# A change to a kernel

A Trainium2 kernel in Tile for eight cores. Each change is traced through the code before it is run; then its result is given, and at the end why.

## The inputs

From the reference program:

~~~python
kernel_name = 'mk_macaron_d1_jaxref_r2_fcdcc5'
_drawn_inputs = setup_float32
def setup_float32(seed: int=0):
    np.random.seed(seed)
    _w = jnp.asarray
    def _L0_attn_setup():
        import jax, jax.numpy as jnp
        import numpy as np
        import math
        B, T, D, H = (2, 1024, 512, 16)
        DH = D // H
        def _rope_tensor(t, dh):
            pos = jnp.arange(t, dtype=jnp.float32)
            angles = pos[:, None] / 10000.0 ** (jnp.arange(0, dh, 2, dtype=jnp.float32) / dh)
            rope = jnp.stack([jnp.cos(angles), jnp.sin(angles)], axis=-1).reshape(t, dh)
            return rope
        def _rotate(x):
            return jnp.stack([-x[..., 1::2], x[..., 0::2]], axis=-1).reshape(x.shape)
        key = jax.random.key(0)
        k1, k2, k3 = jax.random.split(key, 3)
        x = jax.random.normal(k1, (B, T, D), dtype=jnp.float32)
        Wqkv = jax.random.normal(k2, (3 * D, D), dtype=jnp.float32) * 0.02
        bqkv = jnp.zeros((3 * D,), dtype=jnp.float32)
        Wproj = jax.random.normal(k3, (D, D), dtype=jnp.float32) * 0.02
        bproj = jnp.zeros((D,), dtype=jnp.float32)
        return {'x': x, 'Wqkv': Wqkv, 'bqkv': bqkv, 'Wproj': Wproj, 'bproj': bproj}
    _L0_attn_in = _L0_attn_setup()
    def _L0_ffn_setup():
        import jax, jax.numpy as jnp
        import numpy as np
        D_MODEL = 512
        M = 64
        INNER = 16
        key = jax.random.key(0)
        ks = jax.random.split(key, 9)
        def init(k, shape, fan_in):
            bound = 1.0 / np.sqrt(fan_in)
            return jax.random.uniform(k, shape, jnp.float32, -bound, bound)
        x = jax.random.normal(ks[0], (16, 2048, D_MODEL), dtype=jnp.float32)
        Win = init(ks[1], (D_MODEL, M), D_MODEL)
        bin_ = init(ks[2], (M,), D_MODEL)
        W1 = init(ks[3], (M, INNER), 1)
        b1 = init(ks[4], (M, INNER), 1)
        W2 = init(ks[5], (M, INNER), INNER)
        b2 = init(ks[6], (M,), INNER)
        Wout = init(ks[7], (M, D_MODEL), M)
        bout = init(ks[8], (D_MODEL,), M)
        return {'x': x, 'Win': Win, 'bin_': bin_, 'W1': W1, 'b1': b1, 'W2': W2, 'b2': b2, 'Wout': Wout, 'bout': bout}
    _L0_ffn_in = _L0_ffn_setup()
    _d = {'L0_attn_x': _L0_attn_in['x'], 'L0_attn_Wqkv': _L0_attn_in['Wqkv'], 'L0_attn_bqkv': _L0_attn_in['bqkv'], 'L0_attn_Wproj': _L0_attn_in['Wproj'], 'L0_attn_bproj': _L0_attn_in['bproj'], 'L0_ffn_Win': _L0_ffn_in['Win'], 'L0_ffn_bin_': _L0_ffn_in['bin_'], 'L0_ffn_W1': _L0_ffn_in['W1'], 'L0_ffn_b1': _L0_ffn_in['b1'], 'L0_ffn_W2': _L0_ffn_in['W2'], 'L0_ffn_b2': _L0_ffn_in['b2'], 'L0_ffn_Wout': _L0_ffn_in['Wout'], 'L0_ffn_bout': _L0_ffn_in['bout']}
    _x0 = _d['L0_attn_x']
    _d['L0_attn_x'] = jax.random.normal(jax.random.fold_in(jax.random.key(0), 1), (4, 2048, 512), dtype=_x0.dtype)
    del _x0
    return _d
def setup_float32(seed=0):
    import zlib
    import numpy as np
    out = dict(_drawn_inputs(seed))
    spreads = {'L0_attn_bqkv': (0.0, 0.1), 'L0_attn_bproj': (0.0, 0.1)}
    factors = {'L0_ffn_bin_': 8.0}
    for name, (base, spread) in spreads.items():
        noise = np.random.default_rng([zlib.crc32(name.encode()), seed]).standard_normal(out[name].shape)
        drawn = base * np.exp(spread * noise) if base else spread * noise
        out[name] = jnp.asarray(drawn.astype(out[name].dtype))
    for name, factor in factors.items():
        out[name] = (out[name] * factor).astype(out[name].dtype)
    return out
def setup_inputs():
    return {k: jnp.asarray(v).astype(jnp.bfloat16) for k, v in setup_float32(0).items()}
~~~

## The kernel

This version passes the check below. Parts that the changes do not touch are left out, as marked.

~~~python
import ml_dtypes
import numpy as np
from concourse import mybir
from concourse.libnrt import (
    TRN2_NUM_CORES_PER_NODE,
    PhysicalAddress,
    get_dma_mask_from_physical,
    logical_to_physical_core_id,
)
F32 = mybir.dt.float32
BF16 = mybir.dt.bfloat16
ACT = mybir.ActivationFunctionType
OP = mybir.AluOpType
POOL = mybir.EngineType.Pool
D = 512
H = 16
DH = 32
NG = 4
NQ = 4
CW = 256
LT = 1024
VW = 33
S_BUFS = 3
W_BUFS = 1
LOW = 2.0 ** -60
LEAD = 5
def input_shard_spec():
    return {"L0_attn_x": (("core_a", "core_b"), None, None)}
def _tables():
# ... lines 30 to 34 left out
    for r in range(2):
# ... lines 36 to 38 left out
        rope[r, :, 0] = np.tile(tab, (4, 1))
        rope[r, :, 1] = np.tile(1.0 - tab, (4, 1))
# ... lines 41 to 60 left out
def kernel(tc, ins, outs):
    nc = tc.nc
    ins = {k: v[tuple(slice(None) for _ in v.shape)] for k, v in ins.items()}
# ... lines 64 to 72 left out
    with ExitStack() as es:
        cp = es.enter_context(tc.sbuf_pool(name="cp", bufs=1))
        wp = es.enter_context(tc.sbuf_pool(name="wp", bufs=2))
# ... lines 76 to 78 left out
        krecv = [cp.tile([128, NG, CW], BF16, name=f"krecv{q}") for q in range(NQ)]
        vE = [cp.tile([128, 2, H * VW], BF16, name=f"vE{q}") for q in range(NQ)]
        vO = [cp.tile([128, 2, H * VW], BF16, name=f"vO{q}") for q in range(NQ)]
        recv = [
            nc.dram_tensor(f"recv{q}", [4, 512, D], BF16)[:, :, :] for q in range(NQ)
        ]
        shared = [t[:] for t in (*krecv, *vE, *vO)] + recv
        cc = es.enter_context(
            tc.collective(
                replica_groups=[list(range(8))], shared_outs=shared, sems=2 * NQ
            )
        )
        pid = nc.sync.partition_id()
        r = pid % 2
        const = cp.tile([128, 3, 128], BF16, name="const")
        ident, rotp, onesrow = const[:, 0, :], const[:, 1, :], const[:, 2, :]
        xv = x_in[0].rearrange("(n a w i) d -> w a i n d", n=2 * NQ, a=2, w=2, i=64)
        xall = cp.tile([128, NQ, 2, D], BF16, name="xall")
        xt = [xall[:, q] for q in range(NQ)]
        win = cp.tile([128, 4, 128], BF16, name="win")
        w1 = cp.tile([64, 16], BF16, name="w1")
        w2r = cp.tile([8, 128], BF16, name="w2r")
        brow = ep.tile([1, 1792], BF16, name="brow")
        exw = cp.tile([128, 8 * 128], BF16, name="exw")
        gw = cp.tile([128, 8, 128], BF16, name="gw")
        wout = cp.tile([128, D], BF16, name="wout")
        bprow = cp.tile([128, D], BF16, name="bprow")
        wq_sb = ep.tile([128, 12, D], BF16, name="wq_sb")
        wpr_sb = ep.tile([128, 4, D], BF16, name="wpr_sb")
        rope = cp.tile([128, 2, LT], BF16, name="rope")
        mask = cp.tile([128, 2, 64], BF16, name="mask")
        eps = cp.tile([128, 1], F32, name="eps")
        def load_x(lo, hi):
            for a in range(2):
                nc.sync.dma_start(
                    out=xall[64 * a : 64 * a + 64].rearrange("p q j d -> p (q j) d")[
                        :, 2 * lo : 2 * hi
                    ],
                    in_=xv[bass_ds(r, 1), a, :, 2 * lo : 2 * hi].rearrange(
                        "w i n d -> (w i) n d"
                    ),
                )
# ... lines 121 to 162 left out
        causal = cp.tile([128, 2, 512], BF16, name="causal")
# ... lines 164 to 179 left out
        early = [True]
        flip = [0]
        late = {}
        def bank(dt=F32):
            n = 512 if dt == F32 else 1024
            if not late:
                return ps_e.tile([128, n], dt, name="wk")[:]
            if early[0]:
                return late["s"].tile([128, 2 * n], dt, name="sc")[:, 0:n]
            return late["p"].tile([128, n], dt, name="wk")[:]
        def evac(dst, src):
            if early[0]:
                flip[0] += 1
            if early[0] and flip[0] % 2:
                nc.scalar.copy(dst, src)
            else:
                nc.vector.tensor_copy(dst, src)
        bias_f = cp.tile([128, 2], F32, name="bias_f")
        bias_s, bias_g = bias_f[:, 0:1], bias_f[:, 1:2]
        w2c = cp.tile([128, 8], BF16, name="w2c")
        bqk = cp.tile([128, 2, NG], F32, name="bqk")
        bv = cp.tile([128, H, DH], BF16, name="bv")
        wt = cp.tile([128, 3, 4, D], BF16, name="wt")
        wpt = cp.tile([128, 4, D], BF16, name="wpt")
        def small_weights():
# ... lines 205 to 211 left out
            w2p = ps_e.tile([128, 1024], BF16, name="wk")
# ... lines 213 to 268 left out
        def transpose_wproj():
            for kd in range(4):
                p = bank(BF16)
                for k in range(4):
                    nc.tensor.transpose(
                        p[:, 128 * k : 128 * k + 128],
                        wpr_sb[:, k, 128 * kd : 128 * kd + 128],
                        ident,
                    )
                evac(wpt[:, kd, :], p[:, 0:512])
                yield True
        def stats(src):
            st = wp.tile([128, 2, 6], F32, name="st")
            mv = wp.tile([128, 2, 2], F32, name="mv")
            rs = wp.tile([128, 2], F32, name="rs")
            def tile(j):
                nc.vector.bn_stats(st[:, j], src[:, j])
                nc.vector.bn_aggr(mv[:, j], st[:, j])
            return tile, mv, rs
        def layernorm_t(src, xT, sts=None):
            if sts is None:
                sts = stats(src)
                sts[0](0)
                sts[0](1)
            _, mv, rs = sts
            yield False
            nc.scalar.activation(rs[:], mv[:, :, 1], ACT.Ln, bias=eps[:])
            nc.scalar.activation(rs[:], rs[:], ACT.Exp, scale=-0.5)
            yield False
            xh = wp.tile([128, 2, D], BF16, name="xh")
            for j in range(2):
                if early[0] and j:
                    nb = wp.tile([128, 1], F32, name="nb")
                    nc.vector.scalar_tensor_tensor(
                        nb[:], mv[:, j, 0:1], -1.0, rs[:, j : j + 1],
                        op0=OP.mult, op1=OP.mult,
                    )
                    nc.scalar.activation(
                        xh[:, j], src[:, j], ACT.Identity, bias=nb[:],
                        scale=rs[:, j : j + 1],
                    )
                else:
                    nc.vector.tensor_scalar(
                        xh[:, j], src[:, j], mv[:, j, 0:1], rs[:, j : j + 1],
                        op0=OP.subtract, op1=OP.mult,
                    )
            yield False
            yield from transposed(xh, xT)
        def transposed(xh, xT):
            p = None
            for j in range(2):
                if early[0] or j == 0:
                    p = bank(BF16)
                o = 0 if early[0] else 512 * j
                for kd in range(4):
                    nc.tensor.transpose(
                        p[:, o + 128 * kd : o + 128 * kd + 128],
                        xh[:, j, 128 * kd : 128 * kd + 128],
                        ident,
                    )
                if early[0]:
                    evac(
                        xT[:, :, 128 * j : 128 * j + 128],
                        p[:, 0:512].rearrange("p (k c) -> p k c", k=4),
                    )
            if not early[0]:
                nc.vector.tensor_copy(
                    xT[:].rearrange("p k (j c) -> p j k c", j=2),
                    p.rearrange("p (j k c) -> p j k c", j=2, k=4),
                )
            yield True
        def ffn(xT, res, dst, sts=None):
            p = bank()
            for kd in range(4):
                nc.tensor.matmul(
                    p[:, 0:CW], lhsT=win[:, kd, :], rhs=xT[:, kd, :],
                    start=kd == 0, stop=kd == 3,
                )
            sT = wp.tile([128, CW], BF16, name="sT")
            add_bias(sT[:], p[:, 0:CW], bias_s)
            yield True
            hT = wp.tile([128, 8, CW], BF16, name="hT")
            for k in range(0, 8, 2):
                p = bank()
                for e in range(2):
                    nc.tensor.matmul(
                        p[:, CW * e : CW * e + CW],
                        lhsT=exw[:, 128 * (k + e) : 128 * (k + e) + 128],
                        rhs=sT[:], start=True, stop=True,
                    )
                dsth = hT[:, k : k + 2, :]
                srch = p[:, 0:512].rearrange("p (e c) -> p e c", e=2)
                if early[0] and k % 4:
                    nc.scalar.activation(dsth, srch, ACT.Relu)
                else:
                    nc.vector.tensor_scalar(dsth, srch, 0.0, None, op0=OP.max)
                yield True
            p = bank()
            for k in range(8):
                nc.tensor.matmul(
                    p[:, 0:CW], lhsT=gw[:, k, :], rhs=hT[:, k, :],
                    start=k == 0, stop=k == 7,
                )
            gT = wp.tile([128, CW], BF16, name="gT")
            add_bias(gT[:], p[:, 0:CW], bias_g)
            yield True
            for j in range(2):
                p = bank()
                fold = early[0] and j == 1 and res.dtype == BF16
                nc.tensor.matmul(
                    p[:, 0:D], lhsT=gT[:, 128 * j : 128 * j + 128], rhs=wout[:],
                    start=True, stop=not fold,
                )
                if fold:
                    nc.tensor.matmul(
                        p[:, 0:D], lhsT=ident, rhs=res[:, j], start=False, stop=True
                    )
                    nc.scalar.copy(dst[:, j], p[:, 0:D])
                else:
                    nc.vector.tensor_tensor(dst[:, j], p[:, 0:D], res[:, j], op=OP.add)
                if sts is not None:
                    sts[0](j)
                yield True
        def add_bias(dst, src, bias):
            if early[0]:
                nc.scalar.activation(dst, src, ACT.Identity, bias=bias)
            else:
                nc.vector.tensor_scalar(dst, src, bias, None, op0=OP.add)
        x1 = [cp.tile([128, 2, D], F32, name=f"x1_{q}") for q in range(NQ)]
        qT = [cp.tile([128, NG, CW], BF16, name=f"qT{q}") for q in range(NQ)]
        kT = [cp.tile([128, NG, CW], BF16, name=f"kT{q}") for q in range(NQ)]
        vown = [cp.tile([128, 2, H, VW], BF16, name=f"vown{q}") for q in range(NQ)]
        kall = [cp.tile([128, NG, 4, 128], BF16, name=f"kall{q}") for q in range(NQ)]
        for q in range(NQ):
            nc.vector.memset(vown[q][:, :, :, 32:33], 1.0)
        def qk(q, xT, c, dstT):
            xT = xT() if callable(xT) else xT
            cs = slice(CW * q, CW * q + CW)
            for g0 in range(0, NG, 2):
                raw = wp.tile([128, 2, CW], BF16, name="raw")
# ... lines 409 to 423 left out
                t1 = wp.tile([128, 2, CW], BF16, name="t1")
# ... lines 425 to 434 left out
                t2 = wp.tile([128, 2, CW], BF16, name="t2")
# ... lines 436 to 443 left out
                )
        def vproj(q, xT):
            xT = xT() if callable(xT) else xT
            for j in range(2):
# ... lines 448 to 459 left out
        NODE = TRN2_NUM_CORES_PER_NODE
# ... lines 461 to 483 left out
        def kcopy(q, own):
            for a in range(2):
                dst = kall[q][:].rearrange("p g (j a) s -> p g j a s", a=2)[:, :, :, a]
                src = kT[q] if own else krecv[q]
                src = src[:].rearrange("p g (j a i) -> p g j a i", j=2, a=2)[:, :, :, a]
                lo = 64 * (a if own else 1 - a)
                nc.vector.tensor_copy(dst[:, :, :, lo : lo + 64], src)
        def arrive(q):
            cc.wait_inc(
                cc.sems[q], 48, acquire=[krecv[q][:], vE[q][:], vO[q][:]]
            )
            kcopy(q, False)
        SC = DH ** -0.5
        pidx = [0]
        def units(q):
            res = []
            for i in range(2 * q):
                res.append([(2 * i, 0, 256, 0), (2 * i + 1, 0, 256, 256)])
            m = 4 * q
            res.append([(m + 1, 64, 192, 0), (m, 0, 256, 192)])
            res.append([(m + 3, 192, 64, 0), (m + 2, 128, 128, 64)])
            return res
        ysb = {}
        rden = {}
        def vblock(m, h):
            t = vE if m % 2 == 0 else vO
            return t[m // 4][:, (m % 4) // 2, VW * h : VW * h + VW]
        def scores(q, g, u, piece):
            width = sum(s[2] for s in u)
            pt = ptile[pidx[0] % NP]
            pidx[0] += 1
            tiles = [late["s"].tile([128, 2, 512], F32, name="sc") for _ in range(2)]
            for m, c0, w, off in u:
                for h in range(4):
                    nc.tensor.matmul(
                        tiles[h // 2][:, h % 2, off : off + w],
                        lhsT=kall[m // 4][32 * h : 32 * h + 32, g, m % 4, :],
                        rhs=qT[q][32 * h : 32 * h + 32, g, c0 : c0 + w],
                        start=True, stop=True,
                    )
            piece()
            for pr in range(2):
                nc.scalar.activation(
                    pt[:, 2 * pr : 2 * pr + 2, 64 : 64 + width],
                    tiles[pr][:, :, 0:width], ACT.Exp, scale=SC,
                )
            if u[0][0] >= 4 * q:
                b = u[1][3]
                dia = pt[:, :, 64 : 64 + 2 * b].rearrange("p h (b c) -> p h b c", b=2)
                dia = dia[:, :, :, 0:64]
                nc.gpsimd.tensor_tensor(
                    dia, dia, mask[:].unsqueeze(1).broadcast_to([128, 4, 2, 64]),
                    op=OP.mult,
                )
            return pt
        accs = {}
        def values(q, g, ui, us, pt):
            u = us[ui]
            if ui == 0:
                accs[0] = late["a"].tile([128, 2, 4, VW], F32, name="acc")
                accs[1] = set()
            acc, first = accs[0], accs[1]
            n_last = {}
            for vi, v in enumerate(us):
                for si, (m, c0, w, off) in enumerate(v):
                    for tt in range(2):
                        if c0 < 128 * tt + 128:
                            n_last[tt] = (vi, si)
            for si, (m, c0, w, off) in enumerate(u):
                for tt in range(2):
                    lo = 128 * tt - c0
                    if lo + 128 <= 0:
                        continue
                    for h in range(4):
                        if lo >= 0:
                            st = pt[:, h, 64 + off + lo : 64 + off + lo + 128]
                        else:
                            st = pt[:, h, 0:128]
                        nc.tensor.matmul(
                            acc[:, tt, h, :], lhsT=st, rhs=vblock(m, 4 * g + h),
                            start=tt not in first, stop=n_last[tt] == (ui, si),
                            skip_group_check=True,
                        )
                    first.add(tt)
            if ui == len(us) - 1:
                rd = rden[q][:, g]
                nc.vector.reciprocal(rd, acc[:, :, :, 32:33])
                nc.vector.tensor_tensor(
                    ysb[q][:].rearrange("p t (h d) -> p t h d", h=H)[
                        :, :, 4 * g : 4 * g + 4, :
                    ],
                    acc[:, :, :, 0:32], rd.broadcast_to([128, 2, 4, 32]), op=OP.mult,
                )
        flag = {}
        def check(qs):
            n = 32 * len(qs)
            rd = rden_all[:, qs[0] : qs[-1] + 1].rearrange("p q g t h o -> p (q g t h o)")
            good = wp.tile([128, 96], F32, name="good")
            cnt = wp.tile([128, 1], F32, name="cnt")
            cntb = wp.tile([128, 1], BF16, name="cntb")
            nc.vector.tensor_scalar(good[:, 0:n], rd, LOW, None, op0=OP.is_ge)
            nc.vector.scalar_tensor_tensor(
                good[:, 0:n], rd, 1.0 / LOW, good[:, 0:n], op0=OP.is_le, op1=OP.mult
            )
            nc.vector.tensor_reduce(
                cnt[:], good[:, 0:n], axis=mybir.AxisListType.X, op=OP.add
            )
            nc.vector.tensor_copy(cntb[:], cnt[:])
            yield False
            p = bank()
            nc.tensor.matmul(
                p[0:1, 0:1], lhsT=cntb[:], rhs=vown[0][:, 0, 0, 32:33],
                start=True, stop=True,
            )
            flag[qs] = wp.tile([1, 1], mybir.dt.int32, name="flag")
            nc.vector.tensor_scalar(
                flag[qs][:], p[0:1, 0:1], -1.0, 128.0 * n, op0=OP.mult, op1=OP.add
            )
            yield True
        def exact_attention(q):
            prob, probT = (
                t[:].rearrange("p h c -> p (h c)")[:, 0:2048] for t in ptile[0:2]
            )
            nk = q + 1
            sc = late["s"].tile([128, 2, 512], F32, name="sc")
            wk = late["p"].tile([128, 1024], BF16, name="wk")
            acc = wk[:].bitcast(F32)[:, 0:VW]
            mx = wp.tile([128, NQ], F32, name="mx")
            nm = wp.tile([128, 1], F32, name="nm")
            def score(g, h, tt, c):
                s = sc[:, c % 2]
                nc.tensor.matmul(
                    s, lhsT=qT[q][32 * h : 32 * h + 32, g, 128 * tt : 128 * tt + 128],
                    rhs=kall[c][32 * h : 32 * h + 32, g].rearrange("p m c -> p (m c)"),
                    start=True, stop=True,
                )
                if c == q:
                    nc.vector.tensor_tensor(s, s, causal[:, tt], op=OP.add)
                return s
            for g in range(NG):
                for h in range(4):
                    for tt in range(2):
                        for c in range(nk):
                            nc.vector.tensor_reduce(
                                mx[:, c : c + 1], score(g, h, tt, c),
                                axis=mybir.AxisListType.X, op=OP.max,
                            )
                        nc.vector.tensor_reduce(
                            nm[:], mx[:, 0:nk], axis=mybir.AxisListType.X, op=OP.max
                        )
                        nc.vector.tensor_scalar(nm[:], nm[:], -SC, None, op0=OP.mult)
                        for c in range(nk):
                            nc.scalar.activation(
                                prob[:, 512 * c : 512 * c + 512], score(g, h, tt, c),
                                ACT.Exp, scale=SC, bias=nm[:],
                            )
                            for m in range(4):
                                nc.tensor.transpose(
                                    wk[:, 128 * m : 128 * m + 128],
                                    prob[:, 512 * c + 128 * m : 512 * c + 128 * m + 128],
                                    ident,
                                )
                            nc.vector.tensor_copy(
                                probT[:, 512 * c : 512 * c + 512], wk[:, 0:512]
                            )
                        for m in range(4 * nk):
                            nc.tensor.matmul(
                                acc, lhsT=probT[:, 128 * m : 128 * m + 128],
                                rhs=vblock(m, 4 * g + h), start=m == 0, stop=m == 4 * nk - 1,
                            )
                        nc.vector.reciprocal(nm[:], acc[:, 32:33])
                        o0 = DH * (4 * g + h)
                        nc.vector.tensor_scalar(
                            ysb[q][:, tt, o0 : o0 + DH], acc[:, 0:32], nm[:], None,
                            op0=OP.mult,
                        )
            for t in ptile[0:2]:
                nc.vector.memset(t[:, :, 0:64], 0.0)
        def finish(q):
            yT = wp.tile([128, 4, CW], BF16, name="yT")
            yield from transposed(ysb[q], yT)
            x2 = wp.tile([128, 2, D], F32, name="x2")
            sts = stats(x2)
            for j in range(2):
                p = bank()
                for kd in range(4):
                    nc.tensor.matmul(
                        p[:, 0:D], lhsT=yT[:, kd, 128 * j : 128 * j + 128],
                        rhs=wpt[:, kd, :], start=kd == 0, stop=False,
                    )
                nc.tensor.matmul(
                    p[:, 0:D], lhsT=onesrow, rhs=bprow[:], start=False, stop=True
                )
                nc.vector.tensor_tensor(x2[:, j], p[:, 0:D], x1[q][:, j], op=OP.add)
                sts[0](j)
                yield True
            xT = wp.tile([128, 4, CW], BF16, name="xT")
            yield from layernorm_t(x2, xT, sts)
            yield from ffn(xT, x2, ysb[q])
        def ship(qs):
            bad = nc.values_load(
                flag[qs][0:1, 0:1], engines=(ENG.PE, ENG.Activation, ENG.DVE),
                min_val=0, max_val=12288,
            )
            with tc.If(bad > 0):
                for q in qs:
                    exact_attention(q)
                    drain(finish(q))
            for q in qs:
                gather(q, ysb[q])
        ov = out.rearrange("b (q j a w i) d -> b w q a i j d", q=NQ, j=2, a=2, w=2, i=64)
        def gather(q, o):
            sem = cc.sems[NQ + q]
            for arm in tc.SwitchCoreId([POOL], n=4 * NODE):
                me = int(arm) % NODE
                first = arm.logical - arm.logical % 8
                rank = arm.logical % 8
                peer = logical_to_physical_core_id(first, arm.node_id_4, trn_type="TRN2") % NODE
                if rank:
                    pa = PhysicalAddress.from_phys(peer)
                    dst = recv[q][rank // 2].rearrange(
                        "(j a w i) d -> w a i j d", j=2, a=2, w=2
                    )[rank % 2]
                    for a in range(2):
                        cc.remote_dma(
                            dst[a], o[64 * a : 64 * a + 64], remote_sem=sem, pid=pa.pnc,
                            routing_id=pa.rid, dma_engine_mask=masks8(me, peer),
                        )
                else:
                    cc.wait_inc(sem, 7 * 16, acquire=[recv[q]])
            with tc.If(pid == 0):
                part = recv[q][0].rearrange("(j a w i) d -> w a i j d", j=2, a=2, w=2)[1]
                for a in range(2):
                    pa_ = slice(64 * a, 64 * a + 64)
                    nc.sync.dma_start(out=ov[0, 0, q, a], in_=o[pa_])
                nc.sync.dma_start(
                    out=out[1:4, 512 * q : 512 * q + 512, :], in_=recv[q][1:4]
                )
                for a in range(2):
                    nc.sync.dma_start(out=ov[0, 1, q, a], in_=part[a])
        def masks8(a, b):
            m, n = get_dma_mask_from_physical(a, b), 0
            for e in range(16):
                if m >> e & 1:
                    n += 1
                    if n > 8:
                        m &= ~(1 << e)
            return m
        rden_all = cp.tile([128, NQ, NG, 2, 4, 1], F32, name="rden")
        for q in range(NQ):
            ysb[q] = cp.tile([128, 2, D], BF16, name=f"ysb{q}")
            rden[q] = rden_all[:, q]
        x1T = {}
        def x1T_(q):
            return lambda: x1T[q]
        def prework_a(q):
            xT = wp.tile([128, 4, CW], BF16, name="xT")
            yield from layernorm_t(xt[q], xT)
            sts = stats(x1[q])
            yield from ffn(xT, xt[q], x1[q], sts)
            x1T[q] = wp.tile([128, 4, CW], BF16, name="x1T")
            yield from layernorm_t(x1[q], x1T[q], sts)
        def prework_k(q):
            yield from qk(q, x1T[q], 1, kT[q])
            yield from vproj(q, x1T[q])
            kcopy(q, True)
            send(q)
        def prework_q(q):
            yield from qk(q, x1T[q], 0, qT[q])
            if q:
                arrive(q)
        def drain(gen):
            for _ in gen:
                pass
        def prework(q):
            yield from prework_a(q)
            yield from prework_k(q)
            yield from prework_q(q)
        def chain(*gens):
            for gen in gens:
                yield from gen
        def together(*gens):
            gens = list(gens)
            while gens:
                for gen in list(gens):
                    try:
                        next(gen)
                    except StopIteration:
                        gens.remove(gen)
        ENG = mybir.EngineType
# ... lines 774 to 778 left out
        c0 = chain(prework_a(0), qk(0, x1T_(0), 1, kT[0]), vproj(0, x1T_(0)))
        c1 = prework_a(1)
        for k, _ in enumerate(c0):
# ... lines 782 to 794 left out
        early[0] = False
# ... lines 796 to 800 left out
        NP = 5
        ptile = [lp.tile([128, 4, 576], BF16, name=f"pt{k}") for k in range(NP)]
        for t in ptile:
            nc.gpsimd.memset(t[:, :, 0:64], 0.0)
        steps = []
        for q in range(NQ):
            us = units(q)
            for g in range(NG):
                for ui in range(len(us)):
                    steps.append((q, g, ui, us))
        pre = {q: prework(q) for q in range(2, NQ)}
        pre[1] = prework_q(1)
        queue = [pre[1], pre[2], pre[3]]
        def slot():
            for gen in list(queue):
                r = next(gen, None)
                if r is None:
                    queue.remove(gen)
                elif r:
                    return
        LAG = 2
        pts = []
        shipped = True
        arrive(0)
        for n, (q, g, ui, us) in enumerate(steps):
            if g == 0 and ui == 0:
                while q and pre[q] in queue:
                    slot()
            if not shipped and not queue:
                ship((0, 1, 2))
                shipped = True
            pts.append(scores(q, g, us[ui], slot))
            if n >= LAG:
                m = steps[n - LAG]
                values(*m, pts[n - LAG])
                if q < 2 and n % 2:
                    slot()
                if m[1] == NG - 1 and m[2] == len(m[3]) - 1:
                    if m[0] < NQ - 1:
                        queue.append(finish(m[0]))
                    if m[0] == NQ - 2:
                        queue.append(check((0, 1, 2)))
                        shipped = False
        for n in range(len(steps) - LAG, len(steps)):
            values(*steps[n], pts[n])
        early[0] = True
        while queue:
            slot()
        if not shipped:
            ship((0, 1, 2))
        drain(chain(check((3,)), finish(3)))
        ship((3,))
def bass_ds(start, size):
    import concourse.bass as bass
    return bass.ds(start, size)
~~~

## The check

Each version is built for the chip and then run in the instruction-level simulator with its race detector on. The run must end, and the outputs must be finite and agree with the reference within bounds. A version can fail by a data race, a semaphore race, a deadlock, NaN or inf, wrong values, a read of memory that it has not written, or a refusal by the build. The simulator fills memory that was never written with NaN and refuses most reads of bytes that still belong to an earlier tile. Tile gives a tile its slot at its first write; tiles of one tag take their slots in the order in which the code first writes them, while other ready work may be reordered; a deadlock over slots is found when the kernel is built.

## Change 1, to the kernel above

~~~diff
--- before.py
+++ after.py
@@ -85,7 +85,7 @@
         shared = [t[:] for t in (*krecv, *vE, *vO)] + recv
         cc = es.enter_context(
             tc.collective(
-                replica_groups=[list(range(8))], shared_outs=shared, sems=2 * NQ
+                replica_groups=[list(range(8))], shared_outs=shared, sems=2 * NQ + 1
             )
         )
         pid = nc.sync.partition_id()
@@ -285,7 +285,7 @@
                 nc.vector.bn_stats(st[:, j], src[:, j])
                 nc.vector.bn_aggr(mv[:, j], st[:, j])
             return tile, mv, rs
-        def layernorm_t(src, xT, sts=None):
+        def layernorm_t(src, xT, sts=None, js=(0, 1)):
             if sts is None:
                 sts = stats(src)
                 sts[0](0)
@@ -296,7 +296,7 @@
             nc.scalar.activation(rs[:], rs[:], ACT.Exp, scale=-0.5)
             yield False
             xh = wp.tile([128, 2, D], BF16, name="xh")
-            for j in range(2):
+            for j in js:
                 if early[0] and j:
                     nb = wp.tile([128, 1], F32, name="nb")
                     nc.vector.scalar_tensor_tensor(
@@ -313,13 +313,13 @@
                         op0=OP.subtract, op1=OP.mult,
                     )
             yield False
-            yield from transposed(xh, xT)
-        def transposed(xh, xT):
+            yield from transposed(xh, xT, js)
+        def transposed(xh, xT, js=(0, 1)):
             p = None
-            for j in range(2):
-                if early[0] or j == 0:
+            for j in js:
+                if early[0] or j == js[0]:
                     p = bank(BF16)
-                o = 0 if early[0] else 512 * j
+                o = 0 if early[0] else 512 * (j - js[0])
                 for kd in range(4):
                     nc.tensor.transpose(
                         p[:, o + 128 * kd : o + 128 * kd + 128],
@@ -332,33 +332,39 @@
                         p[:, 0:512].rearrange("p (k c) -> p k c", k=4),
                     )
             if not early[0]:
+                n = len(js)
                 nc.vector.tensor_copy(
-                    xT[:].rearrange("p k (j c) -> p j k c", j=2),
-                    p.rearrange("p (j k c) -> p j k c", j=2, k=4),
+                    xT[:, :, 128 * js[0] : 128 * js[0] + 128 * n].rearrange(
+                        "p k (j c) -> p j k c", j=n
+                    ),
+                    p[:, 0 : 512 * n].rearrange("p (j k c) -> p j k c", j=n, k=4),
                 )
             yield True
-        def ffn(xT, res, dst, sts=None):
+        def ffn(xT, res, dst, sts=None, js=(0, 1)):
+            w = 128 * len(js)
+            cs = slice(128 * js[0], 128 * js[0] + w)
             p = bank()
             for kd in range(4):
                 nc.tensor.matmul(
-                    p[:, 0:CW], lhsT=win[:, kd, :], rhs=xT[:, kd, :],
+                    p[:, 0:w], lhsT=win[:, kd, :], rhs=xT[:, kd, cs],
                     start=kd == 0, stop=kd == 3,
                 )
             sT = wp.tile([128, CW], BF16, name="sT")
-            add_bias(sT[:], p[:, 0:CW], bias_s)
+            add_bias(sT[:, cs], p[:, 0:w], bias_s)
             yield True
             hT = wp.tile([128, 8, CW], BF16, name="hT")
-            for k in range(0, 8, 2):
+            n = 512 // w
+            for k in range(0, 8, n):
                 p = bank()
-                for e in range(2):
+                for e in range(n):
                     nc.tensor.matmul(
-                        p[:, CW * e : CW * e + CW],
+                        p[:, w * e : w * e + w],
                         lhsT=exw[:, 128 * (k + e) : 128 * (k + e) + 128],
-                        rhs=sT[:], start=True, stop=True,
-                    )
-                dsth = hT[:, k : k + 2, :]
-                srch = p[:, 0:512].rearrange("p (e c) -> p e c", e=2)
-                if early[0] and k % 4:
+                        rhs=sT[:, cs], start=True, stop=True,
+                    )
+                dsth = hT[:, k : k + n, cs]
+                srch = p[:, 0:512].rearrange("p (e c) -> p e c", e=n)
+                if early[0] and (k // n) % 2:
                     nc.scalar.activation(dsth, srch, ACT.Relu)
                 else:
                     nc.vector.tensor_scalar(dsth, srch, 0.0, None, op0=OP.max)
@@ -366,13 +372,13 @@
             p = bank()
             for k in range(8):
                 nc.tensor.matmul(
-                    p[:, 0:CW], lhsT=gw[:, k, :], rhs=hT[:, k, :],
+                    p[:, 0:w], lhsT=gw[:, k, :], rhs=hT[:, k, cs],
                     start=k == 0, stop=k == 7,
                 )
             gT = wp.tile([128, CW], BF16, name="gT")
-            add_bias(gT[:], p[:, 0:CW], bias_g)
+            add_bias(gT[:, cs], p[:, 0:w], bias_g)
             yield True
-            for j in range(2):
+            for j in js:
                 p = bank()
                 fold = early[0] and j == 1 and res.dtype == BF16
                 nc.tensor.matmul(
@@ -495,14 +501,24 @@
             kcopy(q, False)
         SC = DH ** -0.5
         pidx = [0]
-        def units(q):
-            res = []
-            for i in range(2 * q):
-                res.append([(2 * i, 0, 256, 0), (2 * i + 1, 0, 256, 256)])
+        def units(q, js):
             m = 4 * q
-            res.append([(m + 1, 64, 192, 0), (m, 0, 256, 192)])
-            res.append([(m + 3, 192, 64, 0), (m + 2, 128, 128, 64)])
-            return res
+            if len(js) == 2:
+                res = [
+                    [(2 * i, 0, 256, 0), (2 * i + 1, 0, 256, 256)] for i in range(2 * q)
+                ]
+                res.append([(m + 1, 64, 192, 0), (m, 0, 256, 192)])
+                res.append([(m + 3, 192, 64, 0), (m + 2, 128, 128, 64)])
+                return res
+            c = 128 * js[0]
+            res = [
+                [(4 * i + k, c, 128, 128 * k) for k in range(4)] for i in range(q)
+            ]
+            m += 2 * js[0]
+            last = [(m + 1, c + 64, 64, 0), (m, c, 128, 64)]
+            if js[0]:
+                last += [(m - 2, c, 128, 192), (m - 1, c, 128, 320)]
+            return res + [last]
         ysb = {}
         rden = {}
         def vblock(m, h):
@@ -537,23 +553,25 @@
                 )
             return pt
         accs = {}
-        def values(q, g, ui, us, pt):
+        def values(q, js, g, ui, us, pt):
             u = us[ui]
             if ui == 0:
                 accs[0] = late["a"].tile([128, 2, 4, VW], F32, name="acc")
-                accs[1] = set()
-            acc, first = accs[0], accs[1]
+                accs[1] = True
+            acc = accs[0]
+            def holds(tt, c0, w):
+                return c0 < 128 * tt + 128 and c0 + w > 128 * tt
             n_last = {}
             for vi, v in enumerate(us):
                 for si, (m, c0, w, off) in enumerate(v):
-                    for tt in range(2):
-                        if c0 < 128 * tt + 128:
+                    for tt in js:
+                        if holds(tt, c0, w):
                             n_last[tt] = (vi, si)
             for si, (m, c0, w, off) in enumerate(u):
-                for tt in range(2):
+                for tt in js:
+                    if not holds(tt, c0, w):
+                        continue
                     lo = 128 * tt - c0
-                    if lo + 128 <= 0:
-                        continue
                     for h in range(4):
                         if lo >= 0:
                             st = pt[:, h, 64 + off + lo : 64 + off + lo + 128]
@@ -561,29 +579,38 @@
                             st = pt[:, h, 0:128]
                         nc.tensor.matmul(
                             acc[:, tt, h, :], lhsT=st, rhs=vblock(m, 4 * g + h),
-                            start=tt not in first, stop=n_last[tt] == (ui, si),
+                            start=accs[1], stop=n_last[tt] == (ui, si),
                             skip_group_check=True,
                         )
-                    first.add(tt)
+                        accs[1] = False
             if ui == len(us) - 1:
-                rd = rden[q][:, g]
-                nc.vector.reciprocal(rd, acc[:, :, :, 32:33])
+                ts = slice(js[0], js[-1] + 1)
+                rd = rden[q][:, g, ts]
+                nc.vector.reciprocal(rd, acc[:, ts, :, 32:33])
                 nc.vector.tensor_tensor(
                     ysb[q][:].rearrange("p t (h d) -> p t h d", h=H)[
-                        :, :, 4 * g : 4 * g + 4, :
+                        :, ts, 4 * g : 4 * g + 4, :
                     ],
-                    acc[:, :, :, 0:32], rd.broadcast_to([128, 2, 4, 32]), op=OP.mult,
+                    acc[:, ts, :, 0:32], rd.broadcast_to([128, len(js), 4, 32]),
+                    op=OP.mult,
                 )
         flag = {}
-        def check(qs):
-            n = 32 * len(qs)
-            rd = rden_all[:, qs[0] : qs[-1] + 1].rearrange("p q g t h o -> p (q g t h o)")
+        def check(qs, js=(0, 1)):
+            n = 16 * len(qs) * len(js)
+            rd = rden_all[:, qs[0] : qs[-1] + 1, :, js[0] : js[-1] + 1, :, 0]
+            if len(js) == 1:
+                rd = rd[:, 0, :, 0]
+            else:
+                rd = rd.rearrange("p q g t h -> p (q g t h)")
             good = wp.tile([128, 96], F32, name="good")
+            gd = good[:, 0:n]
+            if len(js) == 1:
+                gd = gd.rearrange("p (g h) -> p g h", g=NG)
             cnt = wp.tile([128, 1], F32, name="cnt")
             cntb = wp.tile([128, 1], BF16, name="cntb")
-            nc.vector.tensor_scalar(good[:, 0:n], rd, LOW, None, op0=OP.is_ge)
+            nc.vector.tensor_scalar(gd, rd, LOW, None, op0=OP.is_ge)
             nc.vector.scalar_tensor_tensor(
-                good[:, 0:n], rd, 1.0 / LOW, good[:, 0:n], op0=OP.is_le, op1=OP.mult
+                gd, rd, 1.0 / LOW, gd, op0=OP.is_le, op1=OP.mult
             )
             nc.vector.tensor_reduce(
                 cnt[:], good[:, 0:n], axis=mybir.AxisListType.X, op=OP.add
@@ -595,12 +622,12 @@
                 p[0:1, 0:1], lhsT=cntb[:], rhs=vown[0][:, 0, 0, 32:33],
                 start=True, stop=True,
             )
-            flag[qs] = wp.tile([1, 1], mybir.dt.int32, name="flag")
+            flag[qs, js] = wp.tile([1, 1], mybir.dt.int32, name="flag")
             nc.vector.tensor_scalar(
-                flag[qs][:], p[0:1, 0:1], -1.0, 128.0 * n, op0=OP.mult, op1=OP.add
+                flag[qs, js][:], p[0:1, 0:1], -1.0, 128.0 * n, op0=OP.mult, op1=OP.add
             )
             yield True
-        def exact_attention(q):
+        def exact_attention(q, js):
             prob, probT = (
                 t[:].rearrange("p h c -> p (h c)")[:, 0:2048] for t in ptile[0:2]
             )
@@ -622,7 +649,7 @@
                 return s
             for g in range(NG):
                 for h in range(4):
-                    for tt in range(2):
+                    for tt in js:
                         for c in range(nk):
                             nc.vector.tensor_reduce(
                                 mx[:, c : c + 1], score(g, h, tt, c),
@@ -659,12 +686,12 @@
                         )
             for t in ptile[0:2]:
                 nc.vector.memset(t[:, :, 0:64], 0.0)
-        def finish(q):
+        def finish(q, js=(0, 1), after_y=None):
             yT = wp.tile([128, 4, CW], BF16, name="yT")
-            yield from transposed(ysb[q], yT)
+            yield from transposed(ysb[q], yT, js)
             x2 = wp.tile([128, 2, D], F32, name="x2")
             sts = stats(x2)
-            for j in range(2):
+            for j in js:
                 p = bank()
                 for kd in range(4):
                     nc.tensor.matmul(
@@ -678,22 +705,26 @@
                 sts[0](j)
                 yield True
             xT = wp.tile([128, 4, CW], BF16, name="xT")
-            yield from layernorm_t(x2, xT, sts)
-            yield from ffn(xT, x2, ysb[q])
-        def ship(qs):
+            if after_y is not None:
+                yield from after_y
+            yield from layernorm_t(x2, xT, sts, js)
+            yield from ffn(xT, x2, ysb[q], None, js)
+        def ship(qs, js=(0, 1)):
             bad = nc.values_load(
-                flag[qs][0:1, 0:1], engines=(ENG.PE, ENG.Activation, ENG.DVE),
+                flag[qs, js][0:1, 0:1], engines=(ENG.PE, ENG.Activation, ENG.DVE),
                 min_val=0, max_val=12288,
             )
-            with tc.If(bad > 0):
+            with tc.If(bad > 0, preferred_fallthrough_block=False):
                 for q in qs:
-                    exact_attention(q)
-                    drain(finish(q))
+                    exact_attention(q, js)
+                    drain(finish(q, js))
             for q in qs:
-                gather(q, ysb[q])
+                gather(q, js)
         ov = out.rearrange("b (q j a w i) d -> b w q a i j d", q=NQ, j=2, a=2, w=2, i=64)
-        def gather(q, o):
-            sem = cc.sems[NQ + q]
+        def gather(q, js):
+            sem = cc.sems[NQ + q + (len(js) == 1 and js[0])]
+            o = ysb[q]
+            t = slice(js[0], js[-1] + 1)
             for arm in tc.SwitchCoreId([POOL], n=4 * NODE):
                 me = int(arm) % NODE
                 first = arm.logical - arm.logical % 8
@@ -706,21 +737,23 @@
                     )[rank % 2]
                     for a in range(2):
                         cc.remote_dma(
-                            dst[a], o[64 * a : 64 * a + 64], remote_sem=sem, pid=pa.pnc,
-                            routing_id=pa.rid, dma_engine_mask=masks8(me, peer),
+                            dst[a, :, t], o[64 * a : 64 * a + 64, t], remote_sem=sem,
+                            pid=pa.pnc, routing_id=pa.rid, dma_engine_mask=masks8(me, peer),
                         )
                 else:
-                    cc.wait_inc(sem, 7 * 16, acquire=[recv[q]])
+                    cc.wait_inc(sem, 7 * 16, acquire=[recv[q][:, 256 * t.start : 256 * t.stop]])
             with tc.If(pid == 0):
                 part = recv[q][0].rearrange("(j a w i) d -> w a i j d", j=2, a=2, w=2)[1]
                 for a in range(2):
-                    pa_ = slice(64 * a, 64 * a + 64)
-                    nc.sync.dma_start(out=ov[0, 0, q, a], in_=o[pa_])
+                    nc.sync.dma_start(
+                        out=ov[0, 0, q, a][:, t], in_=o[64 * a : 64 * a + 64, t]
+                    )
+                rows = slice(512 * q + 256 * t.start, 512 * q + 256 * t.stop)
                 nc.sync.dma_start(
-                    out=out[1:4, 512 * q : 512 * q + 512, :], in_=recv[q][1:4]
+                    out=out[1:4, rows, :], in_=recv[q][1:4, 256 * t.start : 256 * t.stop]
                 )
                 for a in range(2):
-                    nc.sync.dma_start(out=ov[0, 1, q, a], in_=part[a])
+                    nc.sync.dma_start(out=ov[0, 1, q, a][:, t], in_=part[a][:, t])
         def masks8(a, b):
             m, n = get_dma_mask_from_physical(a, b), 0
             for e in range(16):
@@ -803,11 +836,11 @@
         for t in ptile:
             nc.gpsimd.memset(t[:, :, 0:64], 0.0)
         steps = []
-        for q in range(NQ):
-            us = units(q)
+        for q, js in ((0, (0, 1)), (1, (0, 1)), (2, (0, 1)), (3, (0,)), (3, (1,))):
+            us = units(q, js)
             for g in range(NG):
                 for ui in range(len(us)):
-                    steps.append((q, g, ui, us))
+                    steps.append((q, js, g, ui, us))
         pre = {q: prework(q) for q in range(2, NQ)}
         pre[1] = prework_q(1)
         queue = [pre[1], pre[2], pre[3]]
@@ -820,36 +853,37 @@
                     return
         LAG = 2
         pts = []
-        shipped = True
+        cargo = []
         arrive(0)
-        for n, (q, g, ui, us) in enumerate(steps):
+        for n, (q, js, g, ui, us) in enumerate(steps):
             if g == 0 and ui == 0:
                 while q and pre[q] in queue:
                     slot()
-            if not shipped and not queue:
-                ship((0, 1, 2))
-                shipped = True
+            if cargo and cargo[0][1] not in queue:
+                ship(*cargo.pop(0)[0])
             pts.append(scores(q, g, us[ui], slot))
             if n >= LAG:
                 m = steps[n - LAG]
                 values(*m, pts[n - LAG])
+                if m[2] == NG - 1 and m[3] == len(m[4]) - 1:
+                    queue.append(finish(m[0], m[1]))
+                    if m[0] == 2:
+                        queue.append(check((0, 1, 2)))
+                        cargo.append((((0, 1, 2),), queue[-1]))
+                    if m[0] == 3:
+                        queue.append(check((3,), m[1]))
+                        cargo.append((((3,), m[1]), queue[-1]))
                 if q < 2 and n % 2:
                     slot()
-                if m[1] == NG - 1 and m[2] == len(m[3]) - 1:
-                    if m[0] < NQ - 1:
-                        queue.append(finish(m[0]))
-                    if m[0] == NQ - 2:
-                        queue.append(check((0, 1, 2)))
-                        shipped = False
         for n in range(len(steps) - LAG, len(steps)):
             values(*steps[n], pts[n])
         early[0] = True
         while queue:
             slot()
-        if not shipped:
-            ship((0, 1, 2))
-        drain(chain(check((3,)), finish(3)))
-        ship((3,))
+        for what, _ in cargo:
+            ship(*what)
+        drain(finish(3, (1,), check((3,), (1,))))
+        ship((3,), (1,))
 def bass_ds(start, size):
     import concourse.bass as bass
     return bass.ds(start, size)
~~~

### Trace

1. The diff, hunk by hunk.
- `sems=2 * NQ + 1`: nine semaphores.
- `layernorm_t`, `transposed`, `ffn` take `js`. Tags `xh`, `sT`, `hT`, `gT`, banks from `bank()`, column slices `cs`.
- `units(q, js)`: new score pieces for a half chunk.
- `values`: `js`, `holds`, one `start` per acc bank, sliced `rden`, `ysb`.
- `check`, `flag[qs, js]`: `rden_all` views, tag `flag`.
- `exact_attention`, `finish`, `ship`, `gather` by `js`; `finish` gets `after_y`; `tc.If` gets `preferred_fallthrough_block=False`.
- `steps`: chunk 3 runs as (0,) then (1,). `cargo` replaces `shipped`.
- Tail: `drain(finish(3, (1,), check((3,), (1,))))`.

2. Semaphores. `cc.sems[NQ + q + (len(js) == 1 and js[0])]` gives 4, 5, 6 for q 0 to 2 (False adds 0), 7 for (3, (0,)) and 8 for (3, (1,)). Nine exist, and each of these five has its own wait of `7 * 16`. Each of seven senders issues two DMAs per gather, as before, so the relation of sends to the constant is the passing one. No index collides.

3. Units for the halves. (3, (0,)): i = 0..2 gives four pieces each, offsets 0, 128, 256, 384, width 512. The last is [(13,64,64,0), (12,0,128,64)], width 192. (3, (1,)): m = 14 and the last is [(15,192,64,0), (14,128,128,64), (12,128,128,192), (13,128,128,320)], width 448. Is the diagonal mask placed right? `b = u[1][3]` is 64, so masked columns are 64..128 and 128..192 of `pt`, the first 64 of the odd and then the even diagonal tile, as in the old last unit. Tiles 12 and 13 are fully visible to query columns 128..255, so no mask is due there. Closed.

4. `values`. For (13,64,64,0), tt = 0: lo = -64, so `st = pt[:, h, 0:128]`, 64 zeros and then offset 0. For (15,192,64,0), tt = 1: the same. For (13,128,128,320): columns 384..512 of 576. For full chunks `c0 + w` is 256 always, so `holds` equals the old test.

5. `start=accs[1]` is true once per acc tile. Acc is 2*4*33*4 = 1056 bytes, one bank. The Trainium skill's PSUM page says a `first_mm` clears the written-bits of the whole bank on the quadrants written, so later groups with disjoint columns find clear bits and overwrite. One start, on the first matmul, is one of that page's two idioms. For js = (0,), only `acc[:, 0]` is written, and only `acc[:, ts]` is read. Sound.

6. `check`. For ((0,1,2), (0,1)): n = 16*3*2 = 96, flat view. For ((3,), (0,)): n = 16, rd is [128,4,4], `gd` is [128,4,4], and the reduction reads `good[:, 0:16]`. The expected count is 128*16 = 2048. The keys match those in `ship`. Every `rden` element read was written by `values` of that half.

7. `ffn` with js = (0,): w = 128, n = 4, four products of 128 columns fill the 512 of a bank. `sT`, `hT`, `gT` are written and read over the same `cs`. For js = (1,), `cs` is 128..256, and `gT[:, 128:256]` is what the output matmul reads. No unwritten read here.

8. `transposed`, js = (0,), late: one bank, columns 0..511 written, `p[:, 0:512]` read. It writes `xT[:, :, 0:128]`, which `ffn` reads. For (1,) in the tail `early[0]` is true: o = 0 and columns 128..255 of xT are written. Closed by the matching slices.

9. Statistics in `finish(3, (0,))`. `sts = stats(x2)` makes new `st`, `mv`, `rs` of tags with 2 buffers. The loop is `for j in js:` and calls `sts[0](j)` with j = 0 only, so `nc.vector.bn_aggr(mv[:, j], st[:, j])` writes `mv[:, 0]` alone. What does the normalisation read? `layernorm_t(x2, xT, sts, js)` skips the `sts is None` block and then runs `nc.scalar.activation(rs[:], mv[:, :, 1], ACT.Ln, bias=eps[:])`. The diff leaves that line alone: it still takes both j, hence `mv[:, 1, 1]`. Does anyone write it under this tile? `stats.tile` is the only writer of `mv`, and nothing calls it with 1 here. The bytes are those of an earlier tile of tag `mv`, since earlier `layernorm_t` calls have long cycled both slots. The read is of another tile's data. It lies on the unconditional path: every core runs `finish(3, (0,))`. In the tail `finish(3, (1,))` has the mirror case, with `mv[:, 0, 1]` unwritten. That the resulting `rs[:, 1]` is never used for js = (0,) does not remove the read.

10. Shipping condition. The old test was `not shipped and not queue`; the new one is `cargo[0][1] not in queue`, with the entry being the check generator alone. Can check leave before finish(2)? The queue is finish(2), check. finish(2) yields True three times (transposed, then j = 0, 1), then `layernorm_t` yields False three times. `slot` moves on to the next generator after a False. Pass one: check yields False. Pass two: it yields True. Pass three: it returns None and is removed. finish(2) still has its transpose and the eight yields of `ffn`, the part that writes `ysb[2]`.

11. Does the loop get that far? Chunk 3 has 2*4*4 = 32 steps with one slot each, and pre[3] is drained before them. Even with finish(0) and finish(1) wholly left (12 True each), 24 + 3 + 3 = 30 slots remove check before the last steps. `ship((0, 1, 2))` is then emitted and `gather(2, ...)` sends `ysb[2]` holding the attention output, not the FFN result. Rows of chunk 2 would be wrong. The (3, (0,)) pair is queued the same way, and could be sent early too.

12. `gather` shapes: `dst[a, :, t]` is [64, 1, 512] against `o[64a:64a+64, t]`; `ov[0, 0, q, a][:, t]` likewise; `rows` matches `recv[q][1:4, 256 * t.start : 256 * t.stop]`. `preferred_fallthrough_block` is a builder keyword that the printed lines do not settle; nothing is rested on it. Left-out parts (`small_weights`, `vproj`, `send` and others) are untouched by the diff.

13. Weighing. Two faults stand. The early ship (steps 10, 11) gives finite wrong values, seen only when outputs are compared. The read of the unwritten half of `mv` (step 9) is certain on every schedule and is refused when that Ln executes, before any comparison. The forecast is that the run stops first on a read of bytes that still belong to an earlier `mv` tile.

Verdict before the run: it reads memory that it has not written, or goes out of bounds (chance of passing: 3 in 100).

### Result

The version deadlocked.

~~~text
concourse.bass_interp.DeadlockException: Deadlock detected!
Tile x2_5391 (needed by I-4765, BassTileConditionalBlock from kernel.py::717) is waiting for a slot of tag 'x2' (without tag= or offset=, a tile's tag is its name) of pool 'wp' (bufs=2); only 1 of that tag's slots is held (by x2_4216), but this control-flow block can't start until as many are free as its body uses.
If the tiles on a line above must be live at the same time, raise bufs= for their tag or give some of them another tag.
Core 0, ins I-8126, BassTileSwitchBlock from kernel.py::728 deadlocked waiting for instruction I-4959, InstTensorScalarPtr from kernel.py::683 to complete in instruction I-8126
Core 0, ins I-8126, BassTileSwitchBlock from kernel.py::728 deadlocked waiting for instruction I-4978, InstTensorScalarPtr from kernel.py::683 to complete in instruction I-8126
Core 0, ins I-8126, BassTileSwitchBlock from kernel.py::728 deadlocked waiting for instruction I-5469, InstTensorTensor from kernel.py::394 to complete in instruction I-8126
Core 0, ins I-8126, BassTileSwitchBlock from kernel.py::728 deadlocked waiting for instruction I-5466, InstTensorTensor from kernel.py::394 to complete in instruction I-8126
Core 0, ins I
~~~

## Trying a fix

Steps 10 and 11 found it: `ship((0, 1, 2))` precedes the rest of finish(2), so x2_4216, likely its tile, stays held while the If needs both `x2` slots. Step 9's unwritten half of `mv` also needs mending. An empty queue frees every generator's tiles before any ship.

~~~diff
--- before.py
+++ after.py
@@ -292,7 +292,8 @@
                 sts[0](1)
             _, mv, rs = sts
+            ts = slice(js[0], js[-1] + 1)
             yield False
-            nc.scalar.activation(rs[:], mv[:, :, 1], ACT.Ln, bias=eps[:])
-            nc.scalar.activation(rs[:], rs[:], ACT.Exp, scale=-0.5)
+            nc.scalar.activation(rs[:, ts], mv[:, ts, 1], ACT.Ln, bias=eps[:])
+            nc.scalar.activation(rs[:, ts], rs[:, ts], ACT.Exp, scale=-0.5)
             yield False
             xh = wp.tile([128, 2, D], BF16, name="xh")
@@ -860,5 +861,5 @@
                 while q and pre[q] in queue:
                     slot()
-            if cargo and cargo[0][1] not in queue:
+            if cargo and not queue:
                 ship(*cargo.pop(0)[0])
             pts.append(scores(q, g, us[ui], slot))
~~~

An empty queue means that every queued finish and check has been emitted whole, so no `x2` user follows the If that needs both slots, and each gather follows its FFN writes. If the queue never empties in the loop, the tail ships the cargo. The sliced Ln and Exp read only written statistics. The remaining risk is a hidden fault in the half-row gathers or in the single `start` per bank, which the trace judged sound. Chance of passing: 77 in 100.

The patched version passed the check.

The build now gets past the If, and every core's outputs passed; the patched version was not run on a chip. The patch cures the fault. It orders more than the fault needs: chunks 0 to 2 now always wait for chunk 3's first half as well. `finish(2)` needs sixteen slots to leave the queue, and that half is queued on the very trip that gives the sixteenth, so the queue is not found empty in between. That half could instead be held back until they ship. No run tested the `mv` hunk alone. "no `x2` user follows the If" is false: `drain(finish(3, (1,), check((3,), (1,))))` follows. What holds is that no suspended generator keeps an `x2` across it.

## Why change 1 failed

The rule comes from the message: a control-flow block starts only when as many slots are free as its body uses. The readers that would free the held `x2` are traced after the If and write `ysb[2]`, which the body also writes, so they wait for the If while it waits for them. Before the change, `if not shipped and not queue:` let no generator stay suspended across a ship.

On a chip. The build stops while the instructions are being ordered, so no program exists and nothing reaches a chip.

The trace in hindsight. Steps 10 and 11 found the right place but followed only `ysb[2]` and forecast finite wrong values. The tile that `finish(2)` still holds, `x2 = wp.tile([128, 2, D], F32, name="x2")`, was never set against `drain(finish(q, js))` in the If, which takes the same tag. The two buffers and those lines are printed.

Step 13 ranked a run-time read above everything, though slot deadlocks are found while building. The `mv` read of step 9 is a real flaw in the printed code, but the failing build never reached it. The patched version has neither that read nor the early ship, and no run separated the two.

Step 11's count of 30 slots holds. It runs from the start of chunk 3, whose first two slots already go to the generators ahead, and two of the 32 trips remain to ship in. The report agrees: the tail's `while queue:` leaves no generator suspended, so an If that meets an `x2` held in this way was traced inside the loop.

To carry over. When a change lets a Tile `If` be traced while a generator is suspended, list the tiles that generator still holds and compare their tags and `bufs` with what the If body allocates. Asking only whether its output data is ready misses the slots.
